# A change to a kernel

A Trainium2 kernel in raw Bass. Each change is traced through the code before it is run; then its result is given, and at the end why.

## The inputs

From the reference program:

~~~python
kernel_name = 'mk_perceiver_d1_seqx_r4_5b818a'
~~~

The reference program's inputs, by name, type and shape:

~~~text
x: float32 [2, 256, 256]
ctx_1024: float32 [2, 4096, 256]
L0_xattn_w_q: float32 [256, 1024]
L0_xattn_w_k: float32 [256, 1024]
L0_xattn_w_v: float32 [256, 1024]
L0_xattn_w_o: float32 [1024, 256]
L0_attn_wq: float32 [256, 256]
L0_attn_wk: float32 [256, 256]
L0_attn_wv: float32 [256, 256]
L0_attn_wo: float32 [256, 256]
L0_ffn_Wg: float32 [256, 8]
L0_ffn_bg: float32 [8]
L0_ffn_W1: float32 [8, 256, 256]
L0_ffn_b1: float32 [8, 256]
L0_ffn_W2: float32 [8, 256, 256]
L0_ffn_b2: float32 [8, 256]
~~~

## The kernel

This version passes the check below. Parts that the changes do not touch are left out, as marked.

~~~python
from contextlib import ExitStack
import concourse.bass as bass
from concourse import mybir
FP32 = mybir.dt.float32
FP16 = mybir.dt.float16
BF16 = mybir.dt.bfloat16
ALU = mybir.AluOpType
ACT = mybir.ActivationFunctionType
AX = mybir.AxisListType
P = 128
B, TQ, TK, D = 2, 256, 4096, 256
T = B * TQ
NT = T // P
NC = D // P
XH, XD = 16, 64
HP = XH // 2
STEPS = HP * B
SLOTS = TK // P
KCH = TK // 512
CS = 512 // P
WS = 16.0
XSCALE = XD ** -0.5 / WS
MS = 256.0
SH, SD = 16, 16
E, F = 8, 256
EPS = 1e-5
ES = 256.0
IQ = 12
DV = 7
TC = 9
LN = 9
SC = 0
ACC = 2
MX = 3
PK = 5
PV = 6
TURNED = (2, 6)
PM = 7
K_AT = {1: 0, 4: 1, 8: 2, 11: 3, 14: 4, 17: 5, 20: 6, 23: 7}
V_AT = {2: 1, 6: 2, 10: 3, 14: 4, 18: 5, 22: 6, 26: 7, 30: 0}
MAX_AT = {3: 0, 5: 1, 6: 2, 7: 3, 10: 4, 11: 5, 13: 6, 15: 7, 16: 8, 18: 9, 19: 10, 21: 11, 22: 12,
          24: 13, 25: 14, 27: 15}
Q_AT, SUM_AT, Y_AT, M_AT = 0, 5, 9, 30
TURN_AT = {20: 0, 23: 1, 27: 2, 29: 3}
TURN_BANK = (MX, MX + 1, PK, MX)
TURN_X = (PK, MX)
RATIO = (0, 1, 0, 1, 0, 1, 2, 0)
EXPERTS_AT = (13, 15, 18, 21, 27, 28, 30, 31)
OUT_BANKS = ((6, 7), (0, 1))
XN_BANK, GATE_BANK = 2, 3
AVERAGE_AT = (24, 27)
LN_AT, ROOT_AT, XT_AT = 10, 12, 17
SPLIT_K_AT, SPLIT_V_AT = 16, 12
NU = 2 * KCH
NP = 8
NV = 4
def perceiver(nc, x, ctx, wq, wk, wv, wo, aq, ak, av, ao, gw, gb, w1, b1, w2, b2, out):
    stack = ExitStack()
    def sb(name, shape, dt=FP32):
        return stack.enter_context(nc.sbuf_tensor(name, shape, dt))
    def sem(name):
        return stack.enter_context(nc.semaphore(name))
    with stack:
        ps = stack.enter_context(nc.psum_tensor("ps", [P, 8, 512], FP32))
        ctx_hi = sb("ctx_hi", [P, B, NC, TK], FP16)
        ctx_lo = sb("ctx_lo", [P, B, NC, TK], FP16)
        k1 = sb("k1", [P, B, 2, TK], FP16)
        k2 = sb("k2", [P, B, 2, TK], FP16)
        q1 = sb("q1", [P, B, 2, TQ], FP16)
        q2 = sb("q2", [P, B, 2, TQ], FP16)
# ... lines 71 to 113 left out
        v32 = v_sb[:, :, :, :].rearrange("p n s d -> p (n s d)")
        rq = k1_32[:, 4096:5120].bitcast(BF16).rearrange("p (g t) -> p g t", g=4)
        rk = k1_32[:, 5120:6144].bitcast(BF16).rearrange("p (g t) -> p g t", g=4)
        square = lo32[:, 5120:6144].rearrange("p (n t) -> p n t", n=2)
        inv = lo32[:, 6144:6656]
# ... lines 119 to 125 left out
        o_T = lo32[:, 5120:5632].rearrange("p (n q) -> p n q", n=2)
        place = v32[:, 0:1536].bitcast(BF16).rearrange("p (w i g n) -> p w i g n", w=2, i=3, g=4)
        hid = k2_32[:, 0:1024].rearrange("p (n t) -> p n t", n=2)
        hid_m = k2_32[:, 1024:2048].rearrange("p (n t) -> p n t", n=2)
# ... lines 130 to 214 left out
        s_qx = sem("s_qx")
        s_lx = sem("s_lx")
        s_sl = sem("s_sl")
        s_iq = sem("s_iq")
        s_pl = sem("s_pl")
        s_pq = sem("s_pq")
        s_pk = sem("s_pk")
        s_vp = sem("s_vp")
        s_vx = sem("s_vx")
        s_dd = sem("s_dd")
        s_rt = sem("s_rt")
# ... lines 226 to 242 left out
        def at_least(eng, semaphore, count):
            if not (isinstance(count, int) and count <= 0):
                eng.wait_ge(semaphore, count)
        def context_pair(u):
            j, b = divmod(u, 2)
            return b, j // 2, j % 2, slice(512 * j, 512 * (j + 1))
        def slot_of(hp, b, s):
            return hp * (B * SLOTS) + (b * SLOTS + s)
        def step_of(hp, b):
            return hp * B + b
        def load_count(n, par, each):
            return (n - par) * (each // 2) + each
        def summed(n, s):
            if s < 0:
                return summed(n - 1, s + SLOTS)
            return n * (SLOTS // 2 - 1) + max(s // 2, 1)
        def first_step(hp, b):
            return isinstance(hp, int) and hp == 0 and b == 0
        def prepares(hp, b):
            return not (isinstance(hp, int) and hp == HP - 1 and b == B - 1)
        def row_bank(i, b):
            return (4, 5, PM)[(8 * b + i) % 3]
        def attn_units():
            return [(((b * 4 + g) * 2 + kt) * 2 + jj, b * 4 + g, b, g, kt, jj) for b in range(B)
                    for g in range(4) for kt in range(2) for jj in range(2)]
# ... lines 268 to 311 left out
        def zero_rows(pool):
            pool.wait_ge(s_v, (STEPS - 1) * KCH)
            for w in range(2):
                for c in range(NC):
                    i = nc.gpsimd.memset(aqk_T[:, w, c, :, SD:32], 0.0)
            i.then_inc(s_vone, 1)
        def tail_pool(pool):
            pool.wait_ge(s_pv, STEPS * SLOTS)
            nc.gpsimd.memset(place, 0.0).then_inc(s_tc, 1)
            pool.wait_ge(s_tc, TC + 1)
            for product, parts in enumerate(((0, 0), (0, 1), (1, 0), (0, 2), (1, 1), (2, 0))):
                for w, part in enumerate(parts):
                    i = nc.gpsimd.tensor_copy(
                        place[:, w, part, :, :].rearrange("p g (j n) -> p g j n", j=4)
                        [:, :, :, 4 * product:4 * product + 4],
                        ident[:, 64 * w:64 * w + 64].rearrange("p (g j r) -> p g j r", g=4, j=4))
# ... lines 328 to 359 left out
        def take_turned(act, w):
            act.wait_ge(s_at, w + 1)
            if w < 2:
                if w == 0:
                    act.wait_ge(s_vone, 1)
                nc.scalar.activation(
                    aqk_T[:, w, :, :, 0:SD].rearrange("p c h d -> p (c h) d"),
                    ps[:, TURN_BANK[w], :].rearrange("p (h d) -> p h d", d=SD),
                    ACT.Copy, scale=(1.0, -2.0)[w]).then_inc(s_ac, 1)
            else:
                if w == 2:
                    act.wait_ge(s_v, STEPS * KCH)
                nc.scalar.activation(avo_T[:, w - 2, :, :].rearrange("p c n -> p (c n)"),
                                     ps[:, TURN_BANK[w], :], ACT.Copy).then_inc(s_ac, 1)
        def transposes_batch(pe, b):
            if b == 1:
                pe.wait_ge(s_ac, 4)
            pe.wait_ge(s_ln, (2 + b) * LN)
            for c in range(NC):
                for t in range(2):
                    mm = pe.transpose(ps[:, TURN_X[b], (2 * c + t) * P:(2 * c + t + 1) * P],
                                      xn[:, 2 * b + t, c * P:(c + 1) * P], ident[:, :])
            mm.then_inc(s_xt, 1)
        def take_batch(act, b):
            act.wait_ge(s_xt, NC + b + 1)
            nc.scalar.activation(xnT[:, :, b * TQ:(b + 1) * TQ],
                                 ps[:, TURN_X[b], :].rearrange("p (c t) -> p c t", c=NC), ACT.Copy) \
                .then_inc(s_xc, 1)
        def tail_pe(pe, last_output):
            def turn(b, bank):
                for c in range(NC):
                    for t in range(2):
                        mm = pe.transpose(ps[:, bank, (2 * c + t) * P:(2 * c + t + 1) * P],
                                          xn[:, 2 * b + t, c * P:(c + 1) * P], ident[:, :])
                mm.then_inc(s_xt, 1)
            def turn_output(b):
                pe.wait_ge(s_on2, b + 1)
                turn(b, OUT_BANKS[b][0])
            def project_output(b):
                pe.wait_ge(s_xc, NC + B + b + 1)
                for t in (2 * b, 2 * b + 1):
                    cols = slice(t % 2 * D, (t % 2 + 1) * D)
                    for c in range(NC):
                        mm = pe.matmul(ps[:, OUT_BANKS[b][1], cols], xnT[:, c, t * P:(t + 1) * P],
                                       avo_T[:, 1, c, :], start=(c == 0), stop=(c == NC - 1))
                mm.then_inc(s_y, 1)
            def turn_normalised(b):
                pe.wait_ge(s_ln, (4 + b) * LN)
                if b == 1:
                    pe.wait_ge(s_xl, 1)
                turn(b, XN_BANK)
            def logits(b):
                pe.wait_ge(s_xc, NC + 2 * B + b + 1)
                for t in (2 * b, 2 * b + 1):
                    for c in range(NC):
                        pe.matmul(ps[:, GATE_BANK, t * E:(t + 1) * E], xnT[:, c, t * P:(t + 1) * P],
                                  gw_sb[:, c, :], start=(c == 0), stop=False)
                    mm = pe.matmul(ps[:, GATE_BANK, t * E:(t + 1) * E], ones1[:, :], gb_sb[:, :],
                                   start=False, stop=True)
                mm.then_inc(s_gl, 1)
            def values(b):
                pe.wait_ge(s_xc, NC + b + 1)
                for t in (2 * b, 2 * b + 1):
                    for c in range(NC):
                        mm = pe.matmul(ps[:, t, 0:D], xnT[:, c, t * P:(t + 1) * P],
                                       avo_T[:, 0, c, :], start=(c == 0), stop=(c == NC - 1))
                    mm.then_inc(s_vp, 1)
            def qk(i, b):
                w, g = divmod(i, 4)
                n = 8 * b + i
                if n == 2:
                    pe.wait_ge(s_ya, STEPS)
                if n >= 3:
                    pe.wait_ge(s_lx, n - 2)
                for c in range(NC):
                    mm = pe.matmul(ps[:, row_bank(i, b), 0:TQ],
                                   aqk_T[:, w, c, 4 * g:4 * g + 4, :].rearrange("p h d -> p (h d)"),
                                   xnT[:, c, b * TQ:(b + 1) * TQ],
                                   start=(c == 0), stop=(c == NC - 1))
                mm.then_inc(s_qk, 1)
            def lengths(i, b):
                w = i // 4
                pe.wait_ge(s_sq, 8 * b + i + 1)
                pe.matmul(ps[:, row_bank(i, b), 0:TQ], sel[:, w, :], square[:, i % 2, 0:TQ],
                          start=False, stop=True, skip_group_check=True).then_inc(s_nm, 1)
                pe.matmul(ps[:, 6, b * TQ:(b + 1) * TQ], gather[:, 112 - 16 * i:240 - 16 * i],
                          square[:, i % 2, 0:TQ], start=(i == 0), stop=(i == 7)).then_inc(s_sl, 1)
            def rows_step(i, b):
                if i < 8:
                    qk(i, b)
                if i >= 1:
                    lengths(i - 1, b)
            def place_rows(b):
                pe.wait_ge(s_iq, IQ * (b + 1))
                pe.wait_ge(s_lx, 8 * (b + 1))
                for g in range(4):
                    for w in range(2):
                        if g >= 1:
                            pe.wait_ge((s_pq, s_pk)[w], 4 * b + g)
                        rows = slice(64 * w, 64 * w + 64)
                        for i in range(3):
                            mm = pe.matmul(ps[:, 4 + w, 0:TQ], place[rows, w, i, g, :],
                                           inv_p[rows, i, b * TQ:(b + 1) * TQ],
                                           start=(i == 0), stop=(i == 2))
                        mm.then_inc(s_pl, 1)
            pe.wait_ge(s_ac, 4)
            values(0)
            last_output()
            pe.wait_ge(s_tc, TC)
            for i in range(9):
                rows_step(i, 0)
            transposes_batch(pe, 1)
            pe.wait_ge(s_or, STEPS)
            values(1)
            pe.wait_ge(s_tc, TC + 2)
            place_rows(0)
            pe.wait_ge(s_vx, NT)
            def distances(m, b, g, kt, jj):
                if (g, kt, jj) == (0, 0, 0):
                    pe.wait_ge(s_pq, 4 * (b + 1))
                    pe.wait_ge(s_pk, 4 * (b + 1))
                if m >= 2:
                    pe.wait_ge(s_rt, 2 * (m - 1))
                keys = slice((2 * b + kt) * P, (2 * b + kt + 1) * P)
                queries = slice(b * TQ, (b + 1) * TQ)
                for j in (2 * jj, 2 * jj + 1):
                    rows = slice(32 * j, 32 * j + 32)
                    for i, (k_part, q_part) in enumerate(((0, 0), (0, 1), (1, 0))):
                        pe.matmul(ps[:, j, 0:TQ], qkx[rows, 1, k_part, g, keys],
                                  qkx[rows, 0, q_part, g, queries], start=(i == 0), stop=(i == 2))
                    mm = pe.matmul(ps[:, j, TQ:2 * TQ], rk[rows, g, keys], rq[rows, g, queries],
                                   start=True, stop=True)
                mm.then_inc(s_dd, 1)
            def average(gg, b, g):
                pe.wait_ge(s_wt, gg + 1)
                if gg >= 2:
                    pe.wait_ge(s_oe, gg - 1)
                for kt in range(2):
                    for j in range(4):
                        mm = pe.matmul(ps[32 * j:32 * j + 32, 4 + gg % 2, 0:TQ],
                                       vx[:, 2 * b + kt, 4 * g + j, :], weight[:, g, kt, j, :],
                                       start=(kt == 0), stop=(kt == 1))
                mm.then_inc(s_o, 1)
            def turn_average(gg, b, g):
                pe.wait_ge(s_oe, gg + 1)
                if gg == 4:
                    pe.wait_ge(s_x1, 1)
                for t in range(2):
                    mm = pe.transpose(ps[:, 6 + t, g * P:(g + 1) * P], o_T[:, gg % 2, t * P:(t + 1) * P],
                                      ident[:, :])
                mm.then_inc(s_ot, 1)
            for m, gg, b, g, kt, jj in attn_units():
                if m == 16:
                    place_rows(1)
                distances(m, b, g, kt, jj)
                if m < 9:
                    rows_step(m, 1)
                if m in AVERAGE_AT:
                    average(AVERAGE_AT.index(m), 0, AVERAGE_AT.index(m))
            turn_average(0, 0, 0)
            for g in range(2, 4):
                average(g, 0, g)
                turn_average(g - 1, 0, g - 1)
            turn_average(3, 0, 3)
            turn_output(0)
            project_output(0)
            pe.wait_ge(s_rt, 2 * 32)
            for g in range(4):
                average(4 + g, 1, g)
                if g >= 1:
                    turn_average(3 + g, 1, g - 1)
            turn_average(7, 1, 3)
            turn_output(1)
            turn_normalised(0)
            project_output(1)
# ... lines 535 to 539 left out
            def hidden(i):
                e, it = divmod(i, NC)
                if i >= 2:
                    pe.wait_ge(s_hg, i - 1)
                k = 0
                for c in range(NC):
                    for w_part, x_part in ((0, 0), (0, 1), (1, 0)):
                        mm = pe.matmul(ps[:, 4 + i % 2, :],
                                       w1_p[:, w_part, e, c, it * P:(it + 1) * P],
                                       xnT_p[:, x_part, c, :], start=(k == 0), stop=(k == 5))
                        k += 1
                mm.then_inc(s_h, 1)
            def mask(e):
                if e >= 2:
                    pe.wait_ge(s_hm, NC * (e - 1))
                pe.matmul(ps[:, 6 + e % 2, :], sel_b[:, e, :], best_b[:, :],
                          start=True, stop=True).then_inc(s_bt, 1)
            def outer(i):
                e, it = divmod(i, NC)
                pe.wait_ge(s_hl, i + 1)
                for t in range(NT):
                    for h_part, w_part in ((0, 0), (0, 1), (1, 0)):
                        mm = pe.matmul(ps[:, t, 0:D], hid_p[:, i % 4, h_part, t * P:(t + 1) * P],
                                       w2_p[:, w_part, e, it, :], start=False,
                                       stop=(i == E * NC - 1 and h_part == 1))
                    if i == E * NC - 1 or t == NT - 1:
                        mm.then_inc(s_y, 1)
# ... lines 567 to 587 left out
        def root_of_variance(act, i, tiles):
            act.wait_ge(s_ln, LN * i + 3)
            nc.scalar.activation(rstd[:, tiles], var[:, tiles], ACT.Sqrt).then_inc(s_sd, 1)
        def expert_quarter(k):
            raw, parts = ((w2_raw, w2_p), (w1_raw, w1_p))[k // 4]
            experts = slice(k % 4 * (E // 4), (k % 4 + 1) * (E // 4))
            return [raw[:, k % 4 * 1024:(k % 4 + 1) * 1024]] + \
                [parts[:, i, experts, :, :].rearrange("p e c n -> p (e c n)") for i in range(2)]
        def split_experts_high(act, k):
            if k == 0:
                act.wait_ge(s_ew, 32)
                act.wait_ge(s_v, (STEPS - 1) * KCH)
            if k == 4:
                act.wait_ge(s_v, STEPS * KCH)
            raw, high, _ = expert_quarter(k)
            nc.scalar.activation(high, raw, ACT.Copy, scale=ES).then_inc(s_eh, 1)
        def split_experts_low(dve, k):
            dve.wait_ge(s_eh, k + 1)
            raw, high, low = expert_quarter(k)
            nc.vector.scalar_tensor_tensor(low, raw, ES, high, ALU.mult, ALU.subtract) \
                .then_inc(s_el, 1)
        def tail_act(act):
            def take_values(b):
                act.wait_ge(s_vp, 2 * b + 2)
                for t in (2 * b, 2 * b + 1):
                    nc.scalar.activation(vx[:, t, :, 0:SD],
                                         ps[:, t, 0:D].rearrange("p (h d) -> p h d", d=SD),
                                         ACT.Copy).then_inc(s_vx, 1)
            def squares(i, b):
                act.wait_ge(s_qk, 8 * b + i + 1)
                if 8 * b + i >= 2:
                    act.wait_ge(s_sl, 8 * b + i - 1)
                nc.scalar.activation(square[:, i % 2, 0:TQ], ps[:, row_bank(i, b), 0:TQ], ACT.Square,
                                     scale=(1.0, 0.5)[i // 4]) \
                    .then_inc(s_sq, 1)
            def rows(i, b):
                w, g = divmod(i, 4)
                tokens = slice(b * TQ, (b + 1) * TQ)
                act.wait_ge(s_nm, 8 * b + i + 1)
                nc.scalar.activation(qkx[:, w, 0, g, tokens], ps[:, row_bank(i, b), 0:TQ], ACT.Identity,
                                     bias=vecs[:, 1 - w:2 - w]).then_inc(s_qx, 1)
            def rows_step(i, b):
                if i < 8:
                    squares(i, b)
                if i >= 1:
                    rows(i - 1, b)
            def take_placed(b):
                for g in range(4):
                    act.wait_ge(s_pl, 8 * b + 2 * g + 1)
                    nc.scalar.activation(rq[:, g, b * TQ:(b + 1) * TQ], ps[:, 4, 0:TQ], ACT.Copy) \
                        .then_inc(s_pq, 1)
            act.wait_ge(s_vone, 2)
            take_values(0)
            for i in range(9):
                rows_step(i, 0)
                if i == 3:
                    root_of_variance(act, 2, slice(2, NT))
            take_batch(act, 1)
            take_values(1)
            take_placed(0)
            def flat(v):
                return v.rearrange("p k h q -> p (k h q)")
            def roots(gg):
                act.wait_ge(s_rt, 8 * (gg + 1))
                if gg >= 2:
                    act.wait_ge(s_ra, gg - 1)
                nc.scalar.activation(flat(root[:, gg % 2, :, :, :]), flat(ratio[RATIO[gg]]),
                                     ACT.Sqrt, scale=2.0)
                nc.scalar.activation(flat(ratio[RATIO[gg]]), flat(ratio[RATIO[gg]]),
                                     ACT.Sqrt, scale=2.0, bias=vecs[:, 2:3]).then_inc(s_r2, 1)
            def logarithms(gg, g):
                act.wait_ge(s_ra, gg + 1)
                nc.scalar.activation(flat(weight[:, g, :, :, :]), flat(weight[:, g, :, :, :]),
                                     ACT.Ln).then_inc(s_lg, 1)
            def weights(gg, g):
                act.wait_ge(s_lg, gg + 1)
                nc.scalar.activation(flat(weight[:, g, :, :, :]), flat(weight[:, g, :, :, :]),
                                     ACT.Exp, scale=-2.0).then_inc(s_wt, 1)
            def take_turned_xn(n, b, bank):
                act.wait_ge(s_xt, NC + B + n)
                nc.scalar.activation(xnT[:, :, b * TQ:(b + 1) * TQ],
                                     ps[:, bank, :].rearrange("p (c t) -> p c t", c=NC), ACT.Copy) \
                    .then_inc(s_xc, 1)
            def take_normalised(b):
                act.wait_ge(s_xt, NC + 2 * B + b + 1)
                nc.scalar.activation(xnT_p[:, 0, :, b * TQ:(b + 1) * TQ],
                                     ps[:, XN_BANK, :].rearrange("p (c t) -> p c t", c=NC), ACT.Copy)
                take_turned_xn(B + b + 1, b, XN_BANK)
            for b in range(B):
                for g in range(4):
                    if b == 0:
                        for i in range(4 * g, min(4 * g + 4, 9)):
                            rows_step(i, 1)
                    roots(4 * b + g)
                if b == 0:
                    take_placed(1)
                for g in range(4):
                    logarithms(4 * b + g, g)
                    if (b, g) == (1, 2):
                        take_turned_xn(1, 0, OUT_BANKS[0][0])
                for g in range(4):
                    weights(4 * b + g, g)
            root_of_variance(act, 3, slice(0, 2))
            take_turned_xn(2, 1, OUT_BANKS[1][0])
            take_normalised(0)
            root_of_variance(act, 4, slice(2, NT))
            act.wait_ge(s_bt, 1)
            nc.scalar.activation(b1_T[:, :], ps[:, 7, 0:E * NC], ACT.Copy).then_inc(s_bc, 1)
            take_normalised(1)
            act.wait_ge(s_g, 2)
            nc.scalar.activation(ge[:, :, :], lg[:, :, :], ACT.Exp).then_inc(s_ge, 1)
            for i in range(E * NC + 1):
                if i < E * NC:
                    act.wait_ge(s_h, i + 1)
# ... lines 702 to 705 left out
                if i == 1:
                    act.wait_ge(s_bt, 2)
                    nc.scalar.activation(best_T[:, :], ps[0:E, 7, :], ACT.Copy, scale=ES) \
                        .then_inc(s_bc, 1)
                    nc.scalar.activation(best_b[:, :], ps[0:E, 7, :], ACT.Copy).then_inc(s_bc, 1)
                if i >= 1:
                    act.wait_ge(s_hm, i)
                    if i >= 5:
                        act.wait_ge(s_y, B + i - 4)
                    nc.scalar.activation(hid_p[:, (i - 1) % 4, 0, :], hid_m[:, (i - 1) % 2, :],
                                         ACT.Copy).then_inc(s_hh, 1)
        def row_vectors(dve):
            done = [0]
            def link(i):
                done[0] += 1
                i.then_inc(s_dv, 1)
                dve.wait_ge(s_dv, done[0])
            def ones_at(out, columns):
                return nc.vector.tensor_reduce(out, columns, AX.XY if len(columns.shape) > 2 else AX.X,
                                               ALU.add)
            for i, r in enumerate((16, 17)):
# ... lines 727 to 745 left out
        def tail_dve(dve, variance, normalised):
            def residual(b):
                dve.wait_ge(s_y, b + 1)
                rows = x_sb[:, 2 * b:2 * b + 2, :].rearrange("p t c -> p (t c)")
                nc.vector.tensor_tensor(rows, rows, ps[:, OUT_BANKS[b][1], :], ALU.add) \
                    .then_inc(s_x1, 1)
                dve.wait_ge(s_x1, b + 1)
            def low_xnT(b):
                dve.wait_ge(s_xc, NC + 2 * B + b + 1)
                cols = slice(b * TQ, (b + 1) * TQ)
                nc.vector.tensor_tensor(xnT_p[:, 1, :, cols],
                                        ps[:, XN_BANK, :].rearrange("p (c t) -> p c t", c=NC),
                                        xnT_p[:, 0, :, cols], ALU.subtract).then_inc(s_xl, 1)
            def low_rows(i, b):
                w, g = divmod(i, 4)
                tokens = slice(b * TQ, (b + 1) * TQ)
                dve.wait_ge(s_qx, 8 * b + i + 1)
                nc.vector.scalar_tensor_tensor(
                    qkx[:, w, 1, g, tokens], ps[:, row_bank(i, b), 0:TQ], vecs[:, 1 - w:2 - w],
                    qkx[:, w, 0, g, tokens], ALU.add, ALU.subtract).then_inc(s_lx, 1)
            for i in range(3):
                low_rows(i, 0)
            variance(2, slice(2, NT))
            normalised(2, slice(2, NT))
            for i in range(3, 8):
                low_rows(i, 0)
            def inverses(b, k):
                cols = slice(b * TQ, (b + 1) * TQ)
                v, t, tt, ts = inv[:, cols], inv_t[:, cols], nc.vector.tensor_tensor, \
                    nc.vector.tensor_scalar
                if k == 0:
                    dve.wait_ge(s_sl, 8 * (b + 1))
                    i = ts(v, ps[:, 6, cols], -1.0, 1.0, ALU.mult, ALU.add)
                elif k == 1:
                    i = ts(t, v, 0.0, 1e-18, ALU.is_equal, ALU.mult)
                elif k == 2:
                    i = tt(v, v, t, ALU.add)
                elif k == 3:
                    i = nc.vector.reciprocal(v, v)
                elif k == 4:
                    i = ts(v, v, rvec[:, 6:7], 0.0, ALU.mult, ALU.max)
                elif k == 5:
                    i = ts(t, v, 0.0, rvec[:, 7:8], ALU.is_gt, ALU.mult)
                elif k == 6:
                    i = nc.vector.scalar_tensor_tensor(v, v, rvec[:, 8:9], t, ALU.mult, ALU.add)
                elif k % 2 == 1:
                    i = nc.vector.tensor_copy(inv_p[:, (k - 7) // 2, cols], v)
                else:
                    i = tt(v, v, inv_p[:, (k - 8) // 2, cols], ALU.subtract)
                i.then_inc(s_iq, 1)
                dve.wait_ge(s_iq, IQ * b + k + 1)
            def take_placed(b):
                for g in range(4):
                    dve.wait_ge(s_pl, 8 * b + 2 * g + 2)
                    nc.vector.tensor_copy(rk[:, g, b * TQ:(b + 1) * TQ], ps[:, 5, 0:TQ]) \
                        .then_inc(s_pk, 1)
            for k in range(IQ):
                inverses(0, k)
            take_placed(0)
            def ratios(m, gg, kt, jj):
                dve.wait_ge(s_dd, m + 1)
                if kt == 0 and jj == 0 and RATIO[gg] in RATIO[:gg]:
                    dve.wait_ge(s_ra, max(i for i in range(gg) if RATIO[i] == RATIO[gg]) + 1)
                heads = slice(2 * jj, 2 * jj + 2)
                part = ratio[RATIO[gg]][:, kt, heads, :]
                nc.vector.tensor_scalar(part, ps[:, heads, 0:TQ], 0.0, None, ALU.max) \
                    .then_inc(s_rt, 1)
                dve.wait_ge(s_rt, 2 * m + 1)
                nc.vector.scalar_tensor_tensor(part, ps[:, heads, TQ:2 * TQ], 1e6, part,
                                               ALU.min, ALU.mult).then_inc(s_rt, 1)
            def take_average(gg):
                dve.wait_ge(s_o, gg + 1)
                if gg >= 2:
                    dve.wait_ge(s_ot, gg - 1)
                nc.vector.tensor_copy(o_T[:, gg % 2, :], ps[:, 4 + gg % 2, 0:TQ]).then_inc(s_oe, 1)
            def normalise(b):
                dve.wait_ge(s_ot, 4 * (b + 1))
                o = ps[:, 6:8, :].rearrange("p t (h d) -> p t h d", h=SH)
                for t in range(2):
                    i = nc.vector.reciprocal(orec[:, b, t, :], o[:, t, :, SD])
                i.then_inc(s_dv, 1)
                dve.wait_ge(s_dv, DV + b + 1)
                for t in range(2):
                    i = nc.vector.tensor_tensor(
                        xn[:, 2 * b + t, :].rearrange("p (h d) -> p h d", h=SH), o[:, t, :, 0:SD],
                        orec[:, b, t, :].unsqueeze(2).to_broadcast([P, SH, SD]), ALU.mult)
                i.then_inc(s_on2, 1)
            for m, gg, b, g, kt, jj in attn_units():
                ratios(m, gg, kt, jj)
                if 1 <= m <= 8:
                    low_rows(m - 1, 1)
                if 9 <= m < 15:
                    inverses(1, 2 * (m - 9))
                    inverses(1, 2 * (m - 9) + 1)
                if m == 15:
                    take_placed(1)
                if m in AVERAGE_AT:
                    take_average(AVERAGE_AT.index(m))
            take_average(2)
            take_average(3)
            normalise(0)
            residual(0)
            variance(3, slice(0, 2))
            for gg in range(4, 8):
                take_average(gg)
            normalise(1)
            normalised(3, slice(0, 2))
            residual(1)
            variance(4, slice(2, NT))
            normalised(4, slice(2, NT))
            low_xnT(0)
            low_xnT(1)
            def per_token(v):
                return v.unsqueeze(2).to_broadcast([P, NT, E])
# ... lines 860 to 900 left out
        def _(sp):
            wqk_cols = [w.rearrange("(c p) n -> p c n", p=P) for w in (wq, wk)]
            wv_cols = wv.rearrange("(c p) n -> p c n", p=P)
            def load_wqk(par, hp):
                for i, w in enumerate(wqk_cols):
                    sp.dma_start(wqk_raw[:, par, i, :, :], w[:, :, bass.ds(hp * P, P)]) \
                        .then_inc(s_wqk[par], 16)
            def load_wv(par, hp):
                sp.dma_start(wv_raw[:, par, :, :], wv_cols[:, :, bass.ds(hp * P, P)]) \
                    .then_inc(s_wv[par], 16)
            def load_wo(par, hp):
                sp.dma_start(wo_raw[:, par, :], wo[bass.ds(hp * P, P), :]).then_inc(s_wo[par], 16)
            def copy_k2(n, par):
                for half in range(2):
                    sp.wait_ge(s_kh, n * (2 * KCH) + KCH * (half + 1))
                    keys = slice(half * (TK // 2), (half + 1) * (TK // 2))
                    for h in range(2):
                        rows = slice(64 * h, 64 * h + 64)
                        sp.dma_start(k2[rows, par, h, keys], k1[rows, par, h, keys]) \
                            .then_inc(s_k2[half], 16)
            sp.dma_start(x_sb[:, :, :], x.rearrange("b (t p) c -> p (b t) c", p=P)).then_inc(s_x, 16)
# ... lines 922 to 957 left out
        def _(pe):
            def transposes_x():
                pe.wait_ge(s_ln, LN)
                for c in range(NC):
                    for t in range(NT):
                        mm = pe.transpose(ps[:, MX + c, t * P:(t + 1) * P],
                                          xn[:, t, c * P:(c + 1) * P], ident[:, :])
                    mm.then_inc(s_xt, 1)
            def transposes_ctx(u):
                b, n, half, _ = context_pair(u)
                pe.wait_ge(s_ctx[2 * b + n % 2], 16 * (n // 2 + 1))
                for c in range(NC):
                    if u >= 1:
                        pe.wait_ge((s_tl[0], s_th)[c], (1, 2)[c] * u)
                    for t in range(4):
                        mm = pe.transpose(ps[:, TURNED[c], t * P:(t + 1) * P],
                                          stage[b][:, n % 2, 4 * half + t, c * P:(c + 1) * P],
                                          ident[:, :])
                    mm.then_inc(s_tp, 1)
            def project_q(n, par):
                at_least(pe, s_mr, n)
                pe.wait_ge(s_wqk[par], load_count(n, par, 32))
                for c in range(NC):
                    mm = pe.matmul(ps[:, PM, 0:TQ], wqk_raw[:, par, 0, c, :],
                                   xnT[:, c, par * TQ:(par + 1) * TQ],
                                   start=(c == 0), stop=(c == NC - 1))
                mm.then_inc(s_q, 1)
            def project_k(j, n, par):
                at_least(pe, s_kl, n * KCH + j)
                if j == 0:
                    pe.wait_ge(s_wkl, n + 1)
                keys = slice(512 * j, 512 * (j + 1))
                k = 0
                for c in range(NC):
                    for w, y in ((wk_hi, ctx_hi), (wk_hi, ctx_lo), (wk_lo, ctx_hi)):
                        mm = pe.matmul(ps[:, PK, :], w[:, par, c, :], y[:, par, c, keys],
                                       start=(k == 0), stop=(k == 5))
                        k += 1
                mm.then_inc(s_k, 1)
# ... lines 997 to 1009 left out
            def maxima(u, n, par):
                j, t = divmod(u, 2)
                bank = MX
                if isinstance(n, int) and n == 0:
                    bank = (MX, SC)[u % 2]
                    at_least(pe, s_red, u - 1)
                else:
                    pe.wait_ge(s_red, n * NU + u)
                pe.wait_ge(s_kh, n * (2 * KCH) + 2 * (j + 1))
                if u == 0:
                    pe.wait_ge(s_qh, n + 1)
                for h in range(2):
                    rows = slice(64 * h, 64 * h + 64)
                    mm = pe.matmul(ps[:, bank + 1 - h, :], q1[rows, par, h, t * P:(t + 1) * P],
                                   k1[rows, par, h, 512 * j:512 * (j + 1)], start=True, stop=True)
                mm.then_inc(s_mx, 1)
            def max_rows(n, earlier):
                pe.wait_ge(s_ql, n + 1)
                at_least(pe, s_ya, n - 1 if earlier else 0)
                pe.wait_ge(s_mn, n + 1)
                for t in range(2):
                    mm = pe.transpose(ps[:, PM, t * P:(t + 1) * P], m_neg[:, t, :], ident[:, :])
                mm.then_inc(s_mt, 1)
            def sums(n, par, q_step):
                if q_step is not None:
                    pe.wait_ge(s_ql, q_step + 1)
                pe.wait_ge(s_ps, summed(n, SLOTS - 1))
                for k in range(2):
                    for h in range(2):
                        mm = pe.matmul(ps[64 * h:64 * h + 64, PM, 0:TQ], sixteen[:, :],
                                       psums[:, par, k, h, :], start=(k == 0), stop=(k == 1))
                mm.then_inc(s_sum, 1)
            def project_o(n, par):
                pe.wait_ge(s_on, n + 1)
                pe.wait_ge(s_wo[par], load_count(n, par, 16))
                for t in range(2):
                    mm = pe.matmul(ps[:, PM, t * TQ:(t + 1) * TQ], o_norm[:, t * P:(t + 1) * P],
                                   wo_raw[:, par, :], start=True, stop=True)
                mm.then_inc(s_yx, 1)
# ... lines 1049 to 1063 left out
            def pv(g, s, n):
                pe.wait_ge(s_exp, g + 1)
                if s == 0:
                    at_least(pe, s_or, n)
                if s % CS == 0:
                    pe.wait_ge(s_vc, n * KCH + s // CS + 1)
                for h in range(2):
                    mm = pe.matmul(ps[64 * h:64 * h + 64, ACC, 0:TQ],
                                   v_sb[:, s // CS % NV, s % CS, 64 * h:64 * h + 64],
                                   probs[:, s % NP, h, :], start=(s == 0), stop=(s == SLOTS - 1))
                mm.then_inc(s_pv, 1)
            def step(hp, b):
                n, more, first = step_of(hp, b), prepares(hp, b), first_step(hp, b)
                for s in range(SLOTS):
# ... lines 1078 to 1094 left out
                    if s == SUM_AT and not first:
                        sums(n - 1, 1 - b, n + 1 if more else None)
                    if s == Y_AT and not first:
                        project_o(n - 1, 1 - b)
# ... lines 1099 to 1140 left out
        def _(act):
            def split_k(n, par):
                act.wait_ge(s_wqk[par], load_count(n, par, 32))
                at_least(act, s_k, (n - 1) * KCH)
                nc.scalar.activation(wk_hi[:, par, :, :], wqk_raw[:, par, 1, :, :], ACT.Copy,
                                     scale=WS).then_inc(s_wkh, 1)
            def split_v(n, par):
                act.wait_ge(s_wv[par], load_count(n, par, 16))
                at_least(act, s_v, (n - 1) * KCH)
                nc.scalar.activation(wv_hi[:, par, :, :], wv_raw[:, par, :, :], ACT.Copy,
                                     scale=WS).then_inc(s_wvh, 1)
            def take_q(n, par):
                act.wait_ge(s_q, n + 1)
                for h in range(2):
                    for half in range(2):
                        i = nc.scalar.activation(q1[64 * half:64 * half + 64, par, h, :],
                                                 ps[64 * h:64 * h + 64, PM, 0:TQ], ACT.Copy)
                i.then_inc(s_qh, 1)
            def take_k(j, n, par):
                act.wait_ge(s_k, n * KCH + j + 1)
                for h in range(2):
                    rows = slice(64 * h, 64 * h + 64)
                    nc.scalar.activation(k1[rows, par, h, 512 * j:512 * (j + 1)], ps[rows, PK, :],
                                         ACT.Copy).then_inc(s_kh, 1)
            def take_v(j, n):
                act.wait_ge(s_v, n * KCH + j + 1)
                nc.scalar.activation(v_sb[:, j % NV, :, :],
                                     ps[:, PV, :].rearrange("p (t n) -> p t n", t=CS),
                                     ACT.Copy).then_inc(s_vc, 1)
            def take_max(n, par):
                act.wait_ge(s_mt, n + 1)
                nc.scalar.activation(q2[64:P, par, 0, :], ps[64:P, PM, 0:TQ], ACT.Copy,
                                     scale=1.0 / MS)
                nc.scalar.activation(q2[0:64, par, 1, :], ps[0:64, PM, 0:TQ], ACT.Copy,
                                     scale=1.0 / MS).then_inc(s_mr, 1)
            def context(u):
                b, _, _, keys = context_pair(u)
                for c in range(NC):
                    act.wait_ge(s_tp, 2 * u + c + 1)
                    i = nc.scalar.activation(ctx_hi[:, b, c, keys], ps[:, TURNED[c], :], ACT.Copy)
                    if c == 1:
                        if u >= 4:
                            act.wait_ge(s_tl[1], u - 3)
                        i = nc.scalar.activation(copies[:, u % 4, :], ps[:, TURNED[c], :], ACT.Copy)
                    i.then_inc(s_th, 1)
            def step(hp, b):
# ... lines 1187 to 1219 left out
            for j in range(KCH + 1):
                if j < KCH:
                    context(2 * j)
                if j == 0:
                    act.wait_ge(s_xt, NC)
                    for c in range(NC):
                        nc.scalar.activation(xnT[:, c, :], ps[:, MX + c, :], ACT.Copy) \
                            .then_inc(s_xc, 1)
                    take_q(0, 0)
# ... lines 1229 to 1249 left out
        def _(dve):
            def ln_link(instruction, count):
                instruction.then_inc(s_ln, 1)
                dve.wait_ge(s_ln, count)
            def variance(i, tiles):
                for t in range(NT)[tiles]:
                    last = nc.vector.bn_stats(stats[:, t, :], x_sb[:, t, :])
                ln_link(last, LN * i + 1)
                for t in range(NT)[tiles]:
                    last = nc.vector.bn_aggr(mv[:, t, :], stats[:, t, :])
                ln_link(last, LN * i + 2)
                nc.vector.tensor_scalar(var[:, tiles], mv[:, tiles, 1], EPS, None, ALU.add) \
                    .then_inc(s_ln, 1)
# ... lines 1263 to 1275 left out
            def layernorm(i, tiles):
                variance(i, tiles)
                normalised(i, tiles)
            def low_part(lo, raw, hi):
                return nc.vector.scalar_tensor_tensor(
                    lo.rearrange("p c n -> p (c n)"), raw.rearrange("p c n -> p (c n)"), WS,
                    hi.rearrange("p c n -> p (c n)"), ALU.mult, ALU.subtract)
            def split_k(n, par):
                dve.wait_ge(s_wkh, n + 1)
                low_part(wk_lo[:, par, :, :], wqk_raw[:, par, 1, :, :], wk_hi[:, par, :, :]) \
                    .then_inc(s_wkl, 1)
            def split_v(n, par):
                dve.wait_ge(s_wvh, n + 1)
                low_part(wv_lo[:, par, :, :], wv_raw[:, par, :, :], wv_hi[:, par, :, :]) \
                    .then_inc(s_wvl, 1)
            def take_q(n, par):
                dve.wait_ge(s_qh, n + 1)
                for h in range(2):
                    rows = slice(64 * h, 64 * h + 64)
                    i = nc.vector.tensor_tensor(q2[rows, par, h, :], ps[rows, PM, 0:TQ],
                                                q1[rows, par, h, :], ALU.subtract)
                i.then_inc(s_ql, 1)
            def take_k(j, n, par):
                keys = slice(512 * j, 512 * (j + 1))
                for h in range(2):
                    dve.wait_ge(s_kh, n * (2 * KCH) + 2 * j + h + 1)
                    rows, other = slice(64 * h, 64 * h + 64), slice(64 - 64 * h, P - 64 * h)
                    i = nc.vector.tensor_tensor(k1[other, par, h, keys], ps[rows, PK, :],
                                                k1[rows, par, h, keys], ALU.subtract)
                i.then_inc(s_kl, 1)
            def maxima(u, n):
                j, t = divmod(u, 2)
                dve.wait_ge(s_mx, n * NU + u + 1)
                if u == 0:
                    at_least(dve, s_mn, n)
                bank = SC if isinstance(n, int) and n == 0 and t == 1 else MX
                nc.vector.tensor_reduce(m_part[:, j, t, :], ps[:, bank:bank + 2, :], AX.X, ALU.max) \
                    .then_inc(s_red, 1)
            def take_max(n):
                dve.wait_ge(s_red, n * NU + NU)
                at_least(dve, s_mt, n)
                nc.vector.tensor_reduce(m_neg[:, :, 0:P:64], m_part[:, :, :, :].rearrange(
                    "p j t h -> p t h j"), AX.X, ALU.max, negate=True).then_inc(s_mn, 1)
            def context(u):
                b, _, _, keys = context_pair(u)
                dve.wait_ge(s_th, 2 * u + 1)
                nc.vector.tensor_tensor(ctx_lo[:, b, 0, keys], ps[:, TURNED[0], :],
                                        ctx_hi[:, b, 0, keys], ALU.subtract).then_inc(s_tl[0], 1)
            def take_output(n, g):
                dve.wait_ge(s_pv, g + 1)
                at_least(dve, s_on, n)
                nc.vector.tensor_copy(o_raw[:, :], ps[:, ACC, 0:TQ]).then_inc(s_or, 1)
            def normalise(n):
                dve.wait_ge(s_sum, n + 1)
                nc.vector.reciprocal(o_rec[:, :], ps[:, PM, 0:TQ]).then_inc(s_rs, 1)
                dve.wait_ge(s_or, n + 1)
                dve.wait_ge(s_rs, n + 1)
                at_least(dve, s_yx, n)
                nc.vector.tensor_tensor(o_norm[:, :], o_raw[:, :], o_rec[:, :], ALU.mult) \
                    .then_inc(s_on, 1)
            def add_output(n, par):
                dve.wait_ge(s_yx, n + 1)
                at_least(dve, s_ya, n - 1)
                rows = x_sb[:, 2 * par:2 * par + 2, :].rearrange("p t c -> p (t c)")
                nc.vector.tensor_tensor(rows, rows, ps[:, PM, :], ALU.add).then_inc(s_ya, 1)
            def step(hp, b):
                n, more, first = step_of(hp, b), prepares(hp, b), first_step(hp, b)
# ... lines 1343 to 1410 left out
            def rows_beside(h):
                nc.gpsimd.memset(k2[64 - 64 * h:P - 64 * h, :, h, :], MS).then_inc(s_const, 1)
# ... lines 1413 to 1447 left out
_INS = ["x", "ctx_1024", "L0_xattn_w_q", "L0_xattn_w_k", "L0_xattn_w_v", "L0_xattn_w_o", "L0_attn_wq",
        "L0_attn_wk", "L0_attn_wv", "L0_attn_wo", "L0_ffn_Wg", "L0_ffn_bg", "L0_ffn_W1", "L0_ffn_b1",
        "L0_ffn_W2", "L0_ffn_b2"]
def kernel(**inputs):
# ... lines 1452 to 1457 left out
    for name in _INS:
        a = _np.ascontiguousarray(inputs[name])
        arrays[f"in_{name}_dram"] = a
        args.append(nc.dram_tensor(f"in_{name}_dram", a.shape, _mybir.dt.from_np(a.dtype),
                                   kind="ExternalInput").ap())
    args.append(nc.dram_tensor("out_0_dram", (B, TQ, D), FP32, kind="ExternalOutput").ap())
# ... lines 1464 to 1467 left out
~~~

## The check

Each version is built for the chip and then run in the instruction-level simulator with its race detector on. The run must end, and the outputs must be finite and agree with the reference within bounds. A version can fail by a data race, a semaphore race, a deadlock, NaN or inf, wrong values, a read of memory that it has not written, or a refusal by the build. The simulator fills memory that was never written with NaN and refuses most reads of bytes that still belong to an earlier tile.

## Change 1, to the kernel above

~~~diff
--- before.py
+++ after.py
@@ -49,6 +49,8 @@
 OUT_BANKS = ((6, 7), (0, 1))
 XN_BANK, GATE_BANK = 2, 3
 AVERAGE_AT = (24, 27)
+PLACE_BANKS = ((0, 1), (4, 5))
+ROWS_AHEAD = 3
 LN_AT, ROOT_AT, XT_AT = 10, 12, 17
 SPLIT_K_AT, SPLIT_V_AT = 16, 12
 NU = 2 * KCH
@@ -451,14 +453,17 @@
                     lengths(i - 1, b)
             def place_rows(b):
                 pe.wait_ge(s_iq, IQ * (b + 1))
-                pe.wait_ge(s_lx, 8 * (b + 1))
+                if b == 0:
+                    pe.wait_ge(s_vx, 2)
+                else:
+                    pe.wait_ge(s_lx, 8 * (b + 1))
                 for g in range(4):
                     for w in range(2):
                         if g >= 1:
                             pe.wait_ge((s_pq, s_pk)[w], 4 * b + g)
                         rows = slice(64 * w, 64 * w + 64)
                         for i in range(3):
-                            mm = pe.matmul(ps[:, 4 + w, 0:TQ], place[rows, w, i, g, :],
+                            mm = pe.matmul(ps[:, PLACE_BANKS[b][w], 0:TQ], place[rows, w, i, g, :],
                                            inv_p[rows, i, b * TQ:(b + 1) * TQ],
                                            start=(i == 0), stop=(i == 2))
                         mm.then_inc(s_pl, 1)
@@ -471,6 +476,8 @@
             transposes_batch(pe, 1)
             pe.wait_ge(s_or, STEPS)
             values(1)
+            for i in range(ROWS_AHEAD):
+                rows_step(i, 1)
             pe.wait_ge(s_tc, TC + 2)
             place_rows(0)
             pe.wait_ge(s_vx, NT)
@@ -509,11 +516,11 @@
                                       ident[:, :])
                 mm.then_inc(s_ot, 1)
             for m, gg, b, g, kt, jj in attn_units():
-                if m == 16:
+                if m == 15:
                     place_rows(1)
                 distances(m, b, g, kt, jj)
-                if m < 9:
-                    rows_step(m, 1)
+                if ROWS_AHEAD + m < 9:
+                    rows_step(ROWS_AHEAD + m, 1)
                 if m in AVERAGE_AT:
                     average(AVERAGE_AT.index(m), 0, AVERAGE_AT.index(m))
             turn_average(0, 0, 0)
@@ -634,8 +641,8 @@
             def take_placed(b):
                 for g in range(4):
                     act.wait_ge(s_pl, 8 * b + 2 * g + 1)
-                    nc.scalar.activation(rq[:, g, b * TQ:(b + 1) * TQ], ps[:, 4, 0:TQ], ACT.Copy) \
-                        .then_inc(s_pq, 1)
+                    nc.scalar.activation(rq[:, g, b * TQ:(b + 1) * TQ], ps[:, PLACE_BANKS[b][0], 0:TQ],
+                                         ACT.Copy).then_inc(s_pq, 1)
             act.wait_ge(s_vone, 2)
             take_values(0)
             for i in range(9):
@@ -644,6 +651,8 @@
                     root_of_variance(act, 2, slice(2, NT))
             take_batch(act, 1)
             take_values(1)
+            for i in range(ROWS_AHEAD):
+                rows_step(i, 1)
             take_placed(0)
             def flat(v):
                 return v.rearrange("p k h q -> p (k h q)")
@@ -676,11 +685,11 @@
             for b in range(B):
                 for g in range(4):
                     if b == 0:
-                        for i in range(4 * g, min(4 * g + 4, 9)):
+                        for i in range(ROWS_AHEAD + 4 * g, min(ROWS_AHEAD + 4 * g + 4, 9)):
                             rows_step(i, 1)
+                    if (b, g) == (0, 3):
+                        take_placed(1)
                     roots(4 * b + g)
-                if b == 0:
-                    take_placed(1)
                 for g in range(4):
                     logarithms(4 * b + g, g)
                     if (b, g) == (1, 2):
@@ -797,10 +806,12 @@
             def take_placed(b):
                 for g in range(4):
                     dve.wait_ge(s_pl, 8 * b + 2 * g + 2)
-                    nc.vector.tensor_copy(rk[:, g, b * TQ:(b + 1) * TQ], ps[:, 5, 0:TQ]) \
+                    nc.vector.tensor_copy(rk[:, g, b * TQ:(b + 1) * TQ], ps[:, PLACE_BANKS[b][1], 0:TQ]) \
                         .then_inc(s_pk, 1)
             for k in range(IQ):
                 inverses(0, k)
+            for i in range(ROWS_AHEAD - 1):
+                low_rows(i, 1)
             take_placed(0)
             def ratios(m, gg, kt, jj):
                 dve.wait_ge(s_dd, m + 1)
@@ -832,12 +843,13 @@
                 i.then_inc(s_on2, 1)
             for m, gg, b, g, kt, jj in attn_units():
                 ratios(m, gg, kt, jj)
-                if 1 <= m <= 8:
-                    low_rows(m - 1, 1)
-                if 9 <= m < 15:
-                    inverses(1, 2 * (m - 9))
-                    inverses(1, 2 * (m - 9) + 1)
-                if m == 15:
+                if ROWS_AHEAD + m < 9:
+                    low_rows(ROWS_AHEAD + m - 1, 1)
+                k = 2 * (m - 9 + ROWS_AHEAD)
+                if 0 <= k < IQ:
+                    inverses(1, k)
+                    inverses(1, k + 1)
+                if m == 14:
                     take_placed(1)
                 if m in AVERAGE_AT:
                     take_average(AVERAGE_AT.index(m))
~~~

### Trace

1. The diff, in order.
- Constants: `PLACE_BANKS = ((0, 1), (4, 5))`, `ROWS_AHEAD = 3`.
- PE `place_rows`: for b=0 the wait `s_lx >= 8` becomes `s_vx >= 2`; the output banks become 0/1 for b=0 and stay 4/5 for b=1.
- PE: `rows_step(0..2, 1)` now sits after `values(1)` and before `place_rows(0)`. It touches banks 7, 4, 5 and 6, and `s_qk`, `s_nm`, `s_sl`.
- PE unit loop: `place_rows(1)` moves from m=16 to m=15; `rows_step(3+m, 1)` runs for m<6.
- ACT: the bank in `take_placed`; `rows_step(0..2, 1)` before `take_placed(0)`; the loop starts at 3; `take_placed(1)` goes before `roots(3)`.
- DVE: the bank in `take_placed`; `low_rows(0..1, 1)` after the inverses; then `low_rows(2+m, 1)` for m=0..5, `inverses(1, ·)` at m=6..11, and `take_placed(1)` at m=14.

2. Are banks 0 and 1 free for `place_rows(0)`? `values(0)` writes them with t=0,1. ACT's `take_values(0)` reads them and increments `s_vx` once per t, so `pe.wait_ge(s_vx, 2)` covers both reads. `values(1)` uses banks 2 and 3. The next writer of banks 0 and 1 is `distances(0)`, which waits `s_pq >= 4` and `s_pk >= 4`, the counts of the four ACT and four DVE reads. Within the loop, g>=1 waits for read g of the same bank. Closed on both sides.

3. Does anything rely on the removed `s_lx >= 8`? `distances(0)` reads the low parts of `qkx` for b=0. The new `qk(2, 1)` has n=10 and waits `s_lx >= n - 2 = 8`, earlier on PE. Those writes stay covered.

4. Row banks for the early rows, `(4, 5, PM)[(8b+i)%3]`:
- n=8: bank 7, earlier user n=5, wait `s_lx >= 6`.
- n=9: bank 4, earlier user n=6, wait 7.
- n=10: bank 5, earlier user n=7, wait 8.
- n=11 (m=0): bank 7, wait 9, which is `low_rows(0,1)`.
- n=15 (m=4): bank 4, wait 13, which is `low_rows(4,1)`, the reader of n=12.

`xnT` for b=1 is ready because `values(1)` already waited `s_xc >= 4`. Row banks close.

5. Do the early steps deadlock? PE: `qk(8)`; `qk(9)`, `lengths(0,1)`; `qk(10)`, `lengths(1,1)`; then `place_rows(0)`. ACT: `squares(0)`; `squares(1)`, `rows(0)`; `squares(2)`, `rows(1)`; then `take_placed(0)`. `rows(1)` needs `s_nm >= 10`, given by `lengths(1,1)`, which needs `s_sq >= 10` from `squares(1)`. DVE runs twelve inverses, then waits `s_qx >= 9` and `>= 10`, both given before ACT enters `take_placed(0)`. `place_rows(0)` needs `s_iq >= 12`, reached before those two waits. No cycle.

6. Middle trips. At m=0 PE issues `qk(3,1)` and `lengths(2,1)`; the latter needs `s_sq >= 11`, which is `squares(2,1)`. DVE's `low_rows(2,1)` after `ratios(0)` needs `rows(2,1)`, the first row that ACT takes in its loop at i=3. ACT handles i=3..6 before `roots(0)`, which waits `s_rt >= 8`, that is `ratios(3)`. Before `ratios(3)` DVE needs only `low_rows(4,1)`, which ACT serves before `roots(0)`. PE at m=5 needs `squares(7)`, after `roots(0)`; `ratios(3)` depends on neither. It advances.

7. Last trips. The inverses of b=1 start at m=6 and wait `s_sl >= 16`, from PE's m=5. They end at m=11. PE reaches `place_rows(1)` after `distances(14)`. DVE takes it after `ratios(14)`, which needs `s_dd >= 15`, already issued. ACT takes it after `roots(2)`, which needs `s_rt >= 24`, that is `ratios(11)`. `roots(3)` needs `ratios(15)`, which follows `distances(15)`, after the placing; ACT has left `take_placed(1)` by then. Banks 4 and 5 are covered by `s_lx >= 16`; `average(0)` at m=24 comes after `distances(16)` waited `s_pq >= 8` and `s_pk >= 8`. No hang. The body that increments `s_ra` is not among the printed lines; these waits keep their counts.

8. `square` reuse: `squares(0,1)` waits `s_sl >= 7`, so `lengths(6,0)` has read slot 0; `squares(2,1)` waits `s_sl >= 9`, so `lengths(0,1)` has read slot 0. Closed. The placement of `qkx` and `inv_p` is left out; their rows for b=1 are simply written earlier, and no printed line decides more.

9. Bank 6. `lengths(i, b)` writes `ps[:, 6, b * TQ:(b + 1) * TQ]`: columns 0:256 for b=0 and 256:512 for b=1, one 2 KiB bank. DVE's `inverses(0, 0)` reads `ps[:, 6, cols]`, columns 0:256, over all partitions, after `s_sl >= 8`. What holds PE's `lengths(0,1)` until that read is done? Before the change, `place_rows(0)` came first with `s_iq >= 12`, so the read had completed. Now `lengths(0,1)` precedes that wait.

10. Remaining paths to `lengths(0,1)` are as follows. From DVE to PE: `s_ln >= 27`, `s_or >= STEPS`, `s_lx >= 6`, `s_lx >= 7`. The highest, `s_lx = 7`, is `low_rows(6,0)`, which DVE issues before `inverses(0,0)`. Through ACT: `s_sq >= 9` is `squares(0,1)`, behind `s_qk >= 9`, `s_sl >= 7`, `s_vp` and `s_xt`; none counts an inverse. `lengths(1,1)` adds only `s_lx >= 8`, which is `low_rows(7,0)`, still before the read. The first closing wait, `s_iq >= 12`, comes after both writes.

11. Do disjoint columns save it? The data of columns 0:256 stays: `start=True` clears bits, not data, and the b=0 sums were finished at `stop=(i == 7)`. But the Trainium skill's PSUM page says that a TensorE write and a VectorE read in one bank × quadrant collide even at disjoint columns, with a hardware error and wrong reads, and that guards must be by bank × quadrant. Both operands cover all four quadrants.

12. How near are they in time? DVE reads right after `low_rows(7,0)`; PE must first get ACT's `take_batch(1)`, run `values(1)`, and wait for `take_values(1)` and `squares(0,1)`. The read probably ends first on a usual schedule. That is timing, not an order; a detector comparing only bytes would see nothing, one working by bank sees an unordered pair.

13. Forecast: arithmetic, deadlock counts and the new banks 0/1 hold. The one fault is the lost order between DVE's read of bank 6 in `inverses(0,0)` and PE's writes by `lengths(0,1)` and `lengths(1,1)`, a PSUM bank conflict. If the detector ignores disjoint columns, the version passes.

Verdict before the run: it fails with a data race (chance of passing: 36 in 100).

### Result

The version failed with a data race.

~~~text
PsumBankConflict: PSUM bank conflict (core 0): PE WRITE(ps) and the earlier DVE READ(ps) both use PSUM bank 6, partitions 0-31, and nothing orders them: the earlier instruction is DVE instruction #750 and engine PE is only synchronized with DVE instructions through #748.
Prior Instruction I-7795 : DVE TensorScalarPtr wait:S[s_sl]>=8 out=[dt.float32@ctx_lo_set+6144:[[8192, 128], [1, 256]]] in=[dt.float32@ps_set+3072:[[4096, 128], [1, 256]], -1, 1] op0=AluOpType.mult reverse0=False op1=AluOpType.add reverse1=False apply_transpose=False is_tensor_scalar_addr=False is_scalar_tensor_tensor=False is_tensor_tensor_scan=False negate_second_output=False  update:S[s_iq]++1
Current Instruction I-4454 :  PE Matmult out=[dt.float32@ps_set+3328:[[4096, 128], [1, 256]]] in=[dt.float32@ctx_lo_set+5120:[[8192, 128], [1, 256]], dt.float32@gather_set+112:[[240, 128], [1, 128]]] start_tensor_calc=True stop_tensor_calc=False tile_size=(128, 128) tile_position=(0, 0)  update:S[s_sl]++1
~~~

## Trying a fix

Steps 9 to 12 already find this: DVE #750 is the read of bank 6 in `inverses(0, 0)`, the PE matmul is the gather one of `lengths(0, 1)`, and #748 falls short of that read. PE needs `s_iq >= 1` before that first write; `lengths(1, 1)` then follows.

~~~diff
--- before.py
+++ after.py
@@ -445,4 +445,6 @@
                 pe.matmul(ps[:, row_bank(i, b), 0:TQ], sel[:, w, :], square[:, i % 2, 0:TQ],
                           start=False, stop=True, skip_group_check=True).then_inc(s_nm, 1)
+                if (i, b) == (0, 1):
+                    pe.wait_ge(s_iq, 1)
                 pe.matmul(ps[:, 6, b * TQ:(b + 1) * TQ], gather[:, 112 - 16 * i:240 - 16 * i],
                           square[:, i % 2, 0:TQ], start=(i == 0), stop=(i == 7)).then_inc(s_sl, 1)
~~~

`s_iq` reaches 1 only when the sole bank 6 read of the b=0 inverses completes. That read needs `s_sl >= 8`, supplied earlier by `lengths(7, 0)`, so no cycle arises. Later `s_iq` increments follow the counted one through DVE's own waits. The main risk is a second conflict hidden behind the first, perhaps in the left-out Pool lines or buffer placements; the printed bank and count chains close. Chance of passing: 88 in 100.

The patched version passed the check.

The run confirms that counting the first inverse closes the reported conflict and that no other fault shows in the simulator; the patched version was not run on a chip. The patch cures the fault. Of the b = 0 inverses, `inverses(0, 0)` alone reads bank 6, so the order is no wider than needed. It gives up the overlap of that read with the bank 6 matmul of `lengths(0, 1)` and the PE work behind it; the early row steps stay.

## Why change 1 failed

The deciding rule is in the Trainium skill's PSUM page: two engines in one bank and quadrant must be ordered, even at disjoint columns. Before the change, `pe.wait_ge(s_iq, IQ * (b + 1))` in `place_rows(0)` stood before every b = 1 row step and gave that order. By that page, if the two accesses overlap in time on a chip, the run ends with error 1004 and the read mostly returns wrong data. No run here shows whether they would overlap on a chip.

The trace in hindsight. The forecast was right. Steps 9 and 10 decided it. One phrase in step 10 is false: "`lengths(1,1)` adds only `s_lx >= 8`". It also waits `s_sq >= 10`, from `squares(1, 1)`, which waits `s_qk >= 10` and `s_sl >= 8`. Neither counts an inverse, so the finding stands. The result settles the doubt of steps 12 and 13 about the detector: for these two PSUM accesses, by PE and DVE, the detector works by bank, not by bytes. Step 12's timing remains a guess, not run. Step 7 left the source of `s_ra` open, and step 8 the placement of `qkx` and `inv_p`, because those lines are left out; the patched version passed with both unchanged.

To carry over. When PE work moves ahead of a wait, list every PSUM bank that the moved matmuls write and find the wait that orders them against each other engine's reads and writes of that bank and quadrant, even where the columns are disjoint.
